# A change to a kernel

A Trainium2 kernel in raw Bass. Each change is traced through the code before it is run; then its result is given, and at the end why.

## The inputs

The reference program's inputs, by name, type and shape:

~~~text
x: float32 [8, 64, 224, 224]
L0_conv_W_id: float32 [64, 64, 3, 3]
L0_conv_b_id: float32 [64]
L0_conv_W_dl: float32 [64, 64]
L0_conv_b_dl: float32 [64]
L0_conv_W_al: float32 [64, 64]
L0_conv_b_al: float32 [64]
L0_conv_W1_low: float32 [4, 64]
L0_conv_W2_low: float32 [64, 4]
L0_conv_W_dh: float32 [192, 192]
L0_conv_b_dh: float32 [192]
L0_conv_W_ah: float32 [192, 192]
L0_conv_b_ah: float32 [192]
L0_conv_W1_high: float32 [12, 192]
L0_conv_W2_high: float32 [192, 12]
L0_conv_W_enc: float32 [64, 256, 3, 3]
L0_conv_b_enc: float32 [64]
~~~

## The kernel

This version passes the check below. Parts that the changes do not touch are left out, as marked.

~~~python
from contextlib import ExitStack
import numpy as np
import concourse.bass as bass
from concourse import mybir
ALU = mybir.AluOpType
ACT = mybir.ActivationFunctionType
AX = mybir.AxisListType
F32 = mybir.dt.float32
F16 = mybir.dt.float16
B, C, H, W = 8, 64, 224, 224
HW = H * W
G = 32
# ... lines 13 to 27 left out
ER = 8
NE = H // ER
EH = ER + 2
CH = 4
NTILE = W // 4
NI = 6
NODES = [0.0, 0.75, -0.75, 1.5, -1.5]
STEP = 0.75
VW = NI * NTILE
MN = CH * NTILE
EN = ER * W // 2
# ... lines 39 to 67 left out
def constants():
# ... lines 69 to 89 left out
    fw = fw.reshape(H, 2 * VW)
# ... lines 91 to 114 left out
    return {
        "fh": fh.reshape(2, HALF, NS1).transpose(1, 0, 2).astype(f),
        "fw": np.stack([fw_hi, fw_lo], 1).reshape(2, HALF, 2, 2 * VW).transpose(1, 0, 2, 3),
# ... lines 118 to 125 left out
def conv_preact(nc, t, out):
    x = t["x"]
    scratch = nc.dram_tensor("row_filtered", (2, HALF, H, P), F32, kind="Internal").ap()
    with ExitStack() as top:
# ... lines 130 to 133 left out
        ps = top.enter_context(nc.psum_tensor("ps", [P, 8, 512], F32))
        psum = [ps[:, i, :] for i in range(8)]
# ... lines 136 to 147 left out
        with ExitStack() as mid:
# ... lines 149 to 171 left out
            fw = carve(HALF, 2 * 2 * VW, F16, "w (h b n) -> w h b n", h=2, b=2)
# ... lines 173 to 181 left out
            d_even = carve(P, 2 * EH * VW, F16, "p (b r s n) -> p b r s n", b=2, r=EH, s=2)
            bw = carve(P, 2 * C, F16, "p (i e) -> p i e", i=4)
            records7 = carve(P, NREC * 6, F32, "p (n k) -> p n k", k=6)
            with ExitStack() as pre:
# ... lines 186 to 194 left out
                before_maps(nc, x, t, scratch, psum, sb, sem, rows, rows_out, step_in, xg, pool_of, spot, u_sum, mv, names, c3, partner, fw, halo, s_in,
                            s_hl, halo_hl, shared, spare, w_hi, w_lo, w_max, b_id, scale_row, bias_row, norm_all, u32, b32, even, inside,
                            e_max, einv)
            encoder(nc, x, t, scratch, rows_out, step_in, ps, psum, sb, sem, weff, u32, b32, bn, inside, e_max, einv, b_id, early, e_map, mv_all,
                    fw, s_in, s_hl, halo_hl, d_even, ab, bw, records7, scale_row, bias_row)
        main(nc, x, out, psum, sb, sem, early, e_map, partner, mv_all, norm_all, w_hi, w_lo, w_max)
def normalise(engine, signal, count, v, scale_row, bias_row):
    if v.shape[2] == 1:
        vs, vb = [v.rearrange(p, s=2) for p in ("w h r (s c) -> w (h r s) c", "w h r (s c) -> w (h r) (s c)")]
    elif v.shape[2] == CH:
# ... lines 205 to 213 left out
def before_maps(nc, x, t, scratch, psum, sb, sem, rows, rows_out, step_in, xg, pool_of, spot, u_sum, mv, names, c3, partner, fw, halo, s_in,
                s_hl, halo_hl, shared, spare, w_hi, w_lo, w_max, b_id, scale_row, bias_row, norm_all, u32, b32, even, inside, e_max, einv):
    with ExitStack() as s1:
# ... lines 217 to 308 left out
        FIRST = 24
        after = {"mean": 3, "variance": 9, "project": 15, "weigh": 23, "squeeze": 29, "excite": 33, "bias": 39,
                 "weights0": 45, "weights1": 49, "weights2": 53, "weights3": 57}
        stage_at = {n: s for s, n in after.items()}
        small, low_bank = psum[7], psum[6]
        with nc.Block() as block:
            @block.sync
            def _(sp):
# ... lines 317 to 321 left out
                def write(k):
# ... lines 323 to 326 left out
                    if k == 2:
                        first = FIRST
                        sp.dma_start(scratch[wc, :, 0:FIRST, :].rearrange("w r e -> w (r e)"),
                                     rows[hh][:, 0:FIRST, :, :].rearrange("w r s c -> w (r s c)")).then_inc(rows_first, 16)
# ... lines 331 to 376 left out
            def _(pe):
# ... lines 378 to 422 left out
                def bias():
                    pe.wait_ge(was_ready, 6)
                    for n in range(2):
                        cols = slice(CUT[n], CUT[n + 1])
                        o = psum[6 + n][0:1, 0:CUT[n + 1] - CUT[n]]
# ... lines 428 to 430 left out
                        if n == 0:
                            pe.matmul(psum[6][0:1, 4 * C:5 * C], c3["b_enc"][:, :], c3["ident"][0:C, :], start=False, stop=True)
                    mm.then_inc(e_done, 1)
                def weights(k):
                    sw, n = k // 2, k % 2
# ... lines 436 to 439 left out
                    for sh in range(2):
                        o = psum[4 + k][C * sh:C * sh + C, 0:CUT[n + 1] - CUT[n]]
                        sub = 2 * sh + sw
# ... lines 443 to 455 left out
                for k in range(4):
# ... lines 457 to 460 left out
                    for c in range(C):
# ... lines 462 to 468 left out
                        elif n >= 8:
                            pe.wait_ge(act_rows if n % 2 == 0 else dve_rows, (n - places) // 2 + 1)
                        o = psum[bank][0:HALF, :]
                        near, far = hh, 1 - hh
                        pe.matmul(o[:, 0:width], xg[g][:, near, c % CG, :], fh[:, near, first:first + width], start=True, stop=False)
                        far_out = last_rows(psum[bank][0:HALF, :], 0, reach)
# ... lines 475 to 479 left out
            def _(act):
# ... lines 481 to 492 left out
                def bias():
# ... lines 494 to 498 left out
                    for j, kx, v in ((0, 0, -1.0), (3, 2, -64 / 27)):
                        for n in range(2):
                            g = psum[6 + n][0:1, 0:CUT[n + 1] - CUT[n]].rearrange("p (y x e) -> p y x e", x=3, e=C)
# ... lines 502 to 506 left out
                for k in range(4):
# ... lines 508 to 510 left out
                    for c in range(0, C, 2):
# ... lines 512 to 514 left out
                        ps = psum[bank][0:HALF, 0:256]
# ... lines 516 to 534 left out
            def _(dve):
# ... lines 536 to 614 left out
                def bias():
                    dve.wait_ge(e_done, 1)
                    g = [psum[6 + n][0:1, 0:CUT[n + 1] - CUT[n]].rearrange("p (y x e) -> p y x e", x=3, e=C) for n in range(2)]
# ... lines 618 to 625 left out
                def weights(k, part):
                    sw, n = k // 2, k % 2
                    v = psum[4 + k][:, 0:CUT[n + 1] - CUT[n]]
# ... lines 629 to 632 left out
                    def node(i, w, p):
                        step(dve.scalar_tensor_tensor(u32[:, sw, i, ys, :], g[:, :, 1, :], p, w, ALU.mult, ALU.add))
                    if part == 0:
# ... lines 636 to 639 left out
                        step(dve.tensor_copy(u32[:, sw, 0, ys, :], g[:, :, 0, :]))
                        step(dve.scalar_tensor_tensor(s, g[:, :, 2, :], near * near, u32[:, sw, 0, ys, :], ALU.mult, ALU.add))
                    if part == 1:
                        step(dve.scalar_tensor_tensor(q, g[:, :, 2, :], far * far, u32[:, sw, 0, ys, :], ALU.mult, ALU.add))
                        dve.tensor_copy(u32[:, sw, NI - 1, ys, :], g[:, :, 2, :])
# ... lines 645 to 656 left out
                for k in range(4):
# ... lines 658 to 672 left out
                    for c in range(1, C, 2):
# ... lines 674 to 676 left out
                        ps = psum[bank][0:HALF, 0:256]
# ... lines 678 to 685 left out
                        done, now = len(todo) * (c // 2) // (C // 2), len(todo) * (c // 2 + 1) // (C // 2)
                        for g, cc in todo[done:now]:
                            measure(g, cc)
                        if k == LAST and stage_at.get(c) in stages:
                            stages[stage_at[c]]()
                        for j in range(4):
                            for part_no in range(4):
                                if k == LAST and c == after[f"weights{j}"] + 2 * part_no - (2 if part_no == 3 and j == 3 else 0):
                                    weights(j, part_no)
                    if k == 2:
                        for c in range(C // 2, C):
                            aggregate(c)
                dve.wait_ge(b32_in, 16)
                dve.wait_ge(emx_set, 1)
                step(dve.tensor_reduce(emx[0:6, 4:5], b32[0:6, :], AX.X, ALU.max, apply_absolute_value=True))
                dve.wait_ge(emax_part, 4)
                dve.tensor_reduce(emx[:, 5:6], emx[:, 0:5], AX.X, ALU.max).then_inc(emax_part, 1)
                dve.wait_ge(emax_all, 1)
                step(dve.tensor_scalar(emx[:, 5:6], emx[:, 6:7], 1e-30, None, ALU.max))
                dve.reciprocal(einv[:, :], emx[:, 5:6])
                for k in range(4):
                    dve.tensor_scalar(e_max[:, k:k + 1], emx[:, 5:6], 0.01 * STEP ** k, None, ALU.mult)
            @block.gpsimd
            def _(pool):
                pool.wait_ge(wmax_part, 1)
                pool.partition_all_reduce(wmx[:, 1:2], wmx[:, 0:1], P, bass.bass_isa.ReduceOp.max).then_inc(wmax_all, 1)
                pool.wait_ge(dch, 1)
                pool.wait_ge(var_ready, 1)
                pool.tensor_tensor(root[:, :], lane_var[:, :], mhalf[:, :], ALU.pow).then_inc(root_ready, 1)
                pool.wait_ge(row_ready, 3)
                pool.wait_ge(first_in, 96)
                normalise(pool, normal, 1, halo, scale_row, bias_row).then_inc(normal, 1)
                for u in range(2):
                    normalise(pool, normal, 3 + 2 * u, s_in[u], scale_row, bias_row).then_inc(normal, 1)
                pool.wait_ge(normal, 6)
                pool.wait_ge(s_high, 1)
                pool.tensor_tensor(halo_hl[:, :, 1, :], halo[:, :, 0, :], halo_hl[:, :, 0, :], ALU.subtract).then_inc(s_split, 1)
                for u in range(2):
                    pool.wait_ge(s_high, 2 + u)
                    pool.tensor_tensor(s_hl[u][:, :, :, 1, :].rearrange("w h r e -> w (h r) e"),
                                       s_in[u].rearrange("w h r e -> w (h r) e"),
                                       s_hl[u][:, :, :, 0, :].rearrange("w h r e -> w (h r) e"), ALU.subtract).then_inc(s_split, 1)
                pool.wait_ge(emax_part, 5)
                pool.partition_all_reduce(emx[:, 6:7], emx[:, 5:6], P, bass.bass_isa.ReduceOp.max)\
                    .then_inc(emax_all, 1)
def encoder(nc, x, t, scratch, rows_out, step_in, ps, psum, sb, sem, weff, u32, b32, bn, inside, e_max, einv, b_id, early, e_map, mv_all,
            fw, s_in, s_hl, halo_hl, d_even, ab, bw, records, scale_row, bias_row):
    with ExitStack() as s4:
        d = [d_even, sb(s4, "d_odd", [P, 2, EH, 2, VW], F16)]
        SH, CHR, CHN = SX // 2, CR // 2, 2 * NCH
        sx = [early[:, SH * i:SH * i + SH] for i in range(4)]
        pads_set = sem(s4, "pads_set")
        weights_high = sem(s4, "weights_high")
        weights_ready = sem(s4, "weights_ready")
        bchain = sem(s4, "bchain")
        normal = sem(s4, "normal4")
        s_ready = sem(s4, "s_ready4")
        s_high = sem(s4, "s_high")
        s_split = sem(s4, "s_split")
        gen_done = sem(s4, "gen_done")
        hi_done = sem(s4, "hi_done")
        lo_done = sem(s4, "lo_done")
        carried = sem(s4, "carried")
        conv_done = sem(s4, "conv_done")
        second_copied = sem(s4, "second_copied")
        ab_done = sem(s4, "ab_done")
        scaled = sem(s4, "scaled")
        pos_done = sem(s4, "pos_done")
        z_part = sem(s4, "z_part")
        z_done = sem(s4, "z_done")
        leaky_done = sem(s4, "leaky_done")
        map_done = sem(s4, "map_done")
        stat_in = [sem(s4, f"stat_in{i}") for i in range(4)]
        stat_used = sem(s4, "stat_used")
        aggregated = sem(s4, "aggregated7")
        FIRST = EH - 1
        NCK = CHN * LB
        CPS = 8
        NU = 2 * NE
        def fresh(step):
# ... lines 766 to 771 stand in the diff
            v = e_map[:, n * EN:(n + 1) * EN] if n < NE else early[:, (n - NE) * EN:(n - NE + 1) * EN]
            return v.rearrange("p (k n) -> p k n", k=4)
        def z_of(step):
            return part_of(step + 2)
        def side_of(step):
            return part_of(step + 3)
        LATE = (ROWS - 2 * SX) // EN
        with nc.Block() as block:
            @block.sync
            def _(sp):
                def load(u):
                    if u == HALF // CH - 1:
                        sp.wait_ge(rows_out[1], 32)
                    sp.wait_ge(s_split, u - 3)
                    for wc in range(2):
                        sp.dma_start(s_in[u % 2][:, wc, 0:rows_of(u), :].rearrange("w r e -> w (r e)"),
                                     scratch[wc, :, CH * u + 1:CH * u + 1 + rows_of(u), :].rearrange("w r e -> w (r e)"))\
                          .then_inc(step_in[u % 2], 16)
                def load_stats(k):
                    if k >= NCK:
                        return
                    if k >= 4:
                        sp.wait_ge(stat_used, k - 3)
                    j, c = k // CHN, k % CHN
                    for s in range(2):
                        sp.dma_start(sx[k % 4][C * s:C * s + C, :],
                                     x[j + 1, :, s * HALF + c * CHR:s * HALF + c * CHR + CHR, :].rearrange("c h w -> c (h w)"))\
                          .then_inc(stat_in[k % 4], 16)
                sp.wait_ge(rows_out[0], 32)
                for k in range(2):
                    load_stats(k)
                for u in (4, 5):
                    load(u)
                for k in range(2, 4):
                    load_stats(k)
                for step in range(NE):
                    for i in range(CPS):
                        if i in (1, CPS - 1) and 2 * step + 6 + i // 2 // 3 < NU:
                            load(2 * step + 6 + i // 2 // 3)
                        if step:
                            load_stats(CPS * (step - 1) + 4 + i)
# ... lines 813 to 826 stand in the diff
                        for k, (a, b) in enumerate(((0, 0), (0, 1), (1, 0))):
                            v = fw[:, 0, b, sw * VW:sw * VW + VW]
                            pe.matmul(tiles(o)[:, :, 0:15], lhs[:, 0, a, :], tiles(v)[:, :, 0:15], start=False, stop=False)
                            mm = pe.matmul(both(o), lhs[:, 0, a, :], both(v), start=False, stop=(k == 2))
                    mm.then_inc(gen_done, 1)
                def add_bias(o, i, row):
                    j, v = (0, 1, 2, None, None, 3)[i], 1 if i == NI - 1 else 0
                    parts = [(0, 1, 0), (1, 4, 1)] if row == 0 else [(0, 3, 1), (3, 4, 2)] if row == H - 4 else [(0, 4, 1)]
                    for a, b, kind in parts:
                        m = inside[:, kind:kind + 1, v, :].broadcast_to((P, b - a, NTILE))
                        mm = pe.matmul(o[:, a * NTILE:b * NTILE], bw[:, j, :], m, start=False, stop=(b == 4))
                    return mm
                def conv(step, bank, pair):
                    n = step % 2
                    for place, i in enumerate(pair):
                        o = [psum[bank][C * s:C * s + C, MN * place:MN * place + MN] for s in range(2)]
                        pieces = [(a, b, sw, ky) for a, b in ((0, 0), (0, 1), (1, 0)) for sw in range(2) for ky in range(3)]
                        biased = i not in (3, 4)
                        for k, (a, b, sw, ky) in enumerate(pieces):
                            for s in range(2):
                                r = 4 * s + ky
                                mm = pe.matmul(o[s], weff[a][:, sw, i, ky, :], d[n][:, b, r:r + 4, sw, NTILE * i:NTILE * i + NTILE],
                                               start=(k == 0), stop=(k == len(pieces) - 1 and not biased))
                        if biased:
                            for s in range(2):
                                mm = add_bias(o[s], i, ER * step + 4 * s)
                    return mm
                gen(0, halo_hl)
                for k in range(ER):
                    gen(1 + k, s_hl[k // CH][:, :, k % CH, :, :])
                pe.wait_ge(pads_set, 3)
                pe.wait_ge(weights_ready, 2)
                for step in range(NE):
                    for k in range(fresh(step)):
                        u = 2 * step + 2 + k // CH
                        if k % CH == 0:
                            pe.wait_ge(s_split, u - 1)
                        gen(tile_of(step, k), s_hl[u % 2][:, :, k % CH, :, :])
                    pe.wait_ge(lo_done, FIRST + ER * step - (step == NE - 1))
                    if step == NE - 1:
                        pe.wait_ge(pads_set, 4)
# ... lines 868 to 873 stand in the diff
                        pe.wait_ge(z_done, step)
                    conv(step, 4, (0, 5)).then_inc(conv_done, 1)
            @block.scalar
# ... lines 877 to 883 stand in the diff
                    act.wait_ge(gen_done, CH * (u - 1) + 1)
                    act.copy(s_hl[u % 2][:, :, :, 0, :].rearrange("w h r e -> w (h r) e"),
                             s_in[u % 2].rearrange("w h r e -> w (h r) e")).then_inc(s_high, 1)
                def put(step):
                    act.wait_ge(leaky_done, step + 1)
                    o = e_map[:, step * EN:(step + 1) * EN].rearrange("p (n k) -> p k n", k=4)
                    for k in range(4):
                        ins = act.activation(o[:, k, :], z_of(step)[:, k, :], ACT.Identity, scale=e_max[:, k:k + 1], bias=b_id[:, 0:1])
                    ins.then_inc(map_done, 1)
                def scale(step):
                    act.wait_ge(ab_done, step + 1)
                    if step == LATE - 4:
                        act.wait_ge(rows_out[1], 32)
                    if step == NE - 3:
                        act.wait_ge(stat_used, NCK)
                    if step:
                        act.wait_ge(leaky_done, step)
                    side = side_of(step)
                    for k in (3, 1, 2):
                        ins = act.activation(side[:, k, :], ab[:, k % 2, 1, :], ACT.Copy, scale=2.0 ** k)
                    ins.then_inc(scaled, 1)
                def positive(step):
                    act.wait_ge(z_done, step + 1)
                    act.activation(side_of(step), z_of(step), ACT.Relu, scale=99.0).then_inc(pos_done, 1)
                def copy_second(step):
                    act.wait_ge(conv_done, 2 * step + 1)
                    if step:
                        act.wait_ge(z_part, step)
                    act.copy(ab[:, 1, :, :], ps[:, 5:7, MN:2 * MN]).then_inc(second_copied, 1)
                for k in range(FIRST):
                    hi(k, 0, 1 + k)
                    if k == 1:
                        act.activation(weff[0].rearrange("p s i y e -> p (s i y e)"), u32.rearrange("p s i y e -> p (s i y e)"),
                                       ACT.Identity, scale=einv[:, 0:1]).then_inc(weights_high, 1)
                    if k == 5:
                        split_hi(2)
                split_hi(3)
                for step in range(NE):
                    m = (step + 1) % 2
                    if step:
                        act.wait_ge(conv_done, 2 * step)
                    for k in range(fresh(step)):
                        hi(tile_of(step, k), m, 2 + k)
                        if step and k == 2:
                            scale(step - 1)
                        if k == 4 and 2 * step + 4 < NU:
                            split_hi(2 * step + 4)
                        if step and k == 6:
                            positive(step - 1)
                    if step == NE - 1:
                        scale(step - 1)
                        positive(step - 1)
                    if step + 1 < NE:
                        act.wait_ge(lo_done, FIRST + ER * step)
                        act.copy(d[m][:, :, 0:2, :, :].rearrange("p a r s w -> p a (r s w)"),
                                 d[step % 2][:, :, ER:EH, :, :].rearrange("p a r s w -> p a (r s w)")).then_inc(carried, 1)
                    if 2 * step + 5 < NU:
                        split_hi(2 * step + 5)
                    copy_second(step)
                    if step:
                        put(step - 1)
                scale(NE - 1)
                positive(NE - 1)
                put(NE - 1)
            @block.vector
# ... lines 949 to 955 stand in the diff
                    k, i = j // 2, j % 2
                    if k >= NCK:
                        return
                    if i == 0 and k % CHN == 0 and k:
                        dve.wait_ge(aggregated, k // CHN)
                    if i == 0:
                        dve.wait_ge(stat_in[k % 4], 32 * (k // 4) + 32)
                    ins = dve.bn_stats(records[:, 2 * (k % CHN) + i, :], sx[k % 4][:, i * NT:i * NT + NT])
                    if i == 1:
                        ins.then_inc(stat_used, 1)
                        if k % CHN == CHN - 1:
                            dve.wait_ge(stat_used, k + 1)
                            dve.bn_aggr(mv_all[:, k // CHN, :], records[:, :, :].rearrange("p a b -> p (a b)")).then_inc(aggregated, 1)
                def pairs(step):
                    dve.wait_ge(second_copied, step + 1)
                    dve.tensor_tensor(ab[:, 0, :, :], ps[:, 5:7, 0:MN], ab[:, 1, :, :], ALU.add)
                    ins = dve.tensor_tensor(ab[:, 1, :, :], ps[:, 5:7, 0:MN], ab[:, 1, :, :], ALU.subtract)
                    ins.then_inc(ab_done, 1)
                def outer(step):
                    dve.wait_ge(z_part, step + 1)
                    dve.wait_ge(conv_done, 2 * step + 2)
                    z = z_of(step)
                    dve.tensor_tensor(z[:, 0, :], psum[4][:, 0:MN], z[:, 0, :], ALU.add)
                    dve.tensor_tensor(z[:, 3, :], psum[4][:, MN:2 * MN], z[:, 3, :], ALU.add).then_inc(z_done, 1)
                for a in range(2):
                    dve.memset(d[0][:, a, 0, :, :], 0.0).then_inc(pads_set, 1)
                dve.memset(bw[:, :, :], 0.0).then_inc(pads_set, 1)
                for k in range(FIRST):
                    lo(k, 0, 1 + k)
                    if k == 1:
                        dve.wait_ge(weights_high, 1)
                        dve.scalar_tensor_tensor(weff[1].rearrange("p s i y e -> p (s i y e)"), u32.rearrange("p s i y e -> p (s i y e)"),
                                                 einv[:, 0:1], weff[0].rearrange("p s i y e -> p (s i y e)"), ALU.mult, ALU.subtract)\
                           .then_inc(weights_ready, 1)
                dve.tensor_scalar(bn[0:6, :], b32[0:6, :], einv[0:6, 0:1], None, ALU.mult).then_inc(bchain, 1)
                dve.wait_ge(pads_set, 3)
                dve.wait_ge(bchain, 1)
                dve.tensor_copy(bw[0:6, :, :].rearrange("p i e -> p (i e)"), bn[0:6, :]).then_inc(bchain, 1)
                dve.wait_ge(bchain, 2)
                dve.tensor_tensor(bw[32:38, :, :].rearrange("p i e -> p (i e)"), bn[0:6, :],
                                  bw[0:6, :, :].rearrange("p i e -> p (i e)"), ALU.subtract).then_inc(weights_ready, 1)
                for step in range(NE):
                    m = (step + 1) % 2
                    if step and step + 1 < NE:
                        dve.wait_ge(conv_done, 2 * step)
                    if step == NE - 2:
                        dve.memset(d[m][:, :, EH - 1, :, :], 0.0).then_inc(pads_set, 1)
                    now = 16 * (step - 1)
                    for k in range(fresh(step)):
                        lo(tile_of(step, k), m, 2 + k)
                        if step and k % 2 == 1:
                            stat(now)
                            now += 1
                        if step and k == 5:
                            outer(step - 1)
                    if step == NE - 1:
                        outer(step - 1)
                    while step and now < 16 * step - 3:
                        stat(now)
                        now += 1
                    pairs(step)
                    while step and now < 16 * step:
                        stat(now)
                        now += 1
                outer(NE - 1)
            @block.gpsimd
            def _(pool):
                def normal_rows(u):
                    pool.wait_ge(step_in[u % 2], 32 * (u // 2))
                    normalise(pool, normal, u - 1, s_in[u % 2][:, :, 0:rows_of(u), :], scale_row, bias_row).then_inc(s_ready, 1)
                def split_lo(u):
                    pool.wait_ge(s_high, u - 1)
                    pool.tensor_tensor(s_hl[u % 2][:, :, :, 1, :].rearrange("w h r e -> w (h r) e"),
                                       s_in[u % 2].rearrange("w h r e -> w (h r) e"),
                                       s_hl[u % 2][:, :, :, 0, :].rearrange("w h r e -> w (h r) e"), ALU.subtract).then_inc(s_split, 1)
                def inner(step):
                    pool.wait_ge(ab_done, step + 1)
                    if step:
                        pool.wait_ge(leaky_done, step)
                    if step == LATE - 3:
# ... lines 1036 to 1066 left out
def main(nc, x, out, psum, sb, sem, early, e_map, partner, mv_all, norm_all, w_hi, w_lo, w_max):
    with ExitStack() as s5:
# ... lines 1069 to 1110 left out
        with nc.Block() as block:
# ... lines 1112 to 1169 left out
            def _(dve):
# ... lines 1171 to 1183 left out
                def read_out(i, b):
                    n, p, slot = NB * i + b, b % 2, slot_of(b)
                    dve.wait_ge(stored[p], 64 * (n // 2 if isinstance(n, int) else 7 * i + b // 2) + 64)
                    for g in range(2):
                        dve.wait_ge(tiles, 2 * n + g + 5)
                        for r in range(2):
                            for k in range(2):
                                o, lanes = slice(C * k, C * k + C), slice(C * r, C * r + C)
                                c = (1 + 4 * k + 2 * g) * W
                                dve.scalar_tensor_tensor(stage[p][o, r, g, :], psum[4 * p + 2 * g + r][o, 0:NT], w_max[lanes, 0:1],
# ... lines 1194 to 1211 left out
                step(dve.tensor_copy(quad[:, 1:4, :, :].rearrange("p a j b -> p a (j b)"),
                                     psum[7][:, 0:6 * LB].rearrange("p (a n) -> p a n", a=3)))
# ... lines 1214 to 1241 left out
            def _(pe):
                def conv(n, p):
# ... lines 1244 to 1247 left out
                    for g in range(2):
                        for j, (w, v, t) in enumerate(pieces):
                            ky, kx = t // 3, t % 3
                            for r in range(2):
                                lanes = slice(C * r, C * r + C)
                                for k in range(2):
                                    y = 4 * k + 2 * g + ky
                                    mm = pe.matmul(psum[4 * p + 2 * g + r][C * k:C * k + C, 0:NT], w[lanes, t, :],
                                                   v[lanes, y:y + 2, kx:kx + W], start=(j == 0), stop=(j == len(pieces) - 1))
                        mm.then_inc(tiles, 1)
                for k in range(3):
                    mm = pe.matmul(psum[7][:, 2 * LB * k:2 * LB * k + 2 * LB], partner[:, k, :],
# ... lines 1260 to 1317 left out
~~~

## The check

Each version is built for the chip and then run in the instruction-level simulator with its race detector on. The run must end, and the outputs must be finite and agree with the reference within bounds. A version can fail by a data race, a semaphore race, a deadlock, NaN or inf, wrong values, a read of memory that it has not written, or a refusal by the build. The simulator fills memory that was never written with NaN and refuses most reads of bytes that still belong to an earlier tile.

## Change 1, to the kernel above

~~~diff
--- before.py
+++ after.py
@@ -766,6 +766,9 @@
             return 0 if step == NE - 1 else ER - 1 if step == NE - 2 else ER
         def tile_of(step, k):
             return FIRST + ER * step + k
+        def banks_of(tile):
+            k = tile if tile < FIRST else (tile - FIRST) % ER
+            return (0, 2, 5)[k % 3]
         def rows_of(u):
             return CH - 1 if u == NU - 1 else CH
         def part_of(n):
@@ -813,14 +816,19 @@
             @block.tensor
             def _(pe):
                 def gen(tile, lhs):
-                    if tile >= 2:
+                    k = tile if tile < FIRST else (tile - FIRST) % ER
+                    if k >= 3:
+                        pe.wait_ge(lo_done, tile - 2)
+                    elif k == 2 and tile >= FIRST + ER:
+                        pe.wait_ge(ab_done, (tile - FIRST) // ER)
+                    elif tile >= FIRST:
                         pe.wait_ge(lo_done, tile - 1)
                     for sw in range(2):
                         def tiles(v):
                             return v.rearrange("p (i t) -> p i t", i=NI)
                         def both(v):
                             return tiles(v)[:, :, 2:NTILE].rearrange("p i (h t) -> p i h t", h=2)[:, :, :, 13:27]
-                        o = psum[2 * (tile % 2) + sw][:, 0:VW]
+                        o = psum[banks_of(tile) + sw][:, 0:VW]
                         for k, (a, b) in enumerate(((0, 0), (0, 1), (1, 0))):
                             v = fw[:, 1, b, sw * VW:sw * VW + VW]
                             pe.matmul(tiles(o)[:, :, 15:NTILE], lhs[:, 1, a, :], tiles(v)[:, :, 15:NTILE], start=(k == 0), stop=False)
@@ -868,6 +876,7 @@
                     if step:
                         pe.wait_ge(carried, step)
                         pe.wait_ge(ab_done, step)
+                    pe.wait_ge(lo_done, tile_of(step, min(6, fresh(step))))
                     conv(step, 5, (1, 2))
                     conv(step, 6, (3, 4)).then_inc(conv_done, 1)
                     if step:
@@ -877,7 +886,7 @@
             def _(act):
                 def hi(tile, slot, r):
                     act.wait_ge(gen_done, tile + 1)
-                    q = 2 * (tile % 2)
+                    q = banks_of(tile)
                     act.copy(d[slot][:, 0, r, :, :], ps[:, q:q + 2, 0:VW]).then_inc(hi_done, 1)
                 def split_hi(u):
                     act.wait_ge(s_ready, u - 1)
@@ -949,7 +958,7 @@
             def _(dve):
                 def lo(tile, slot, r):
                     dve.wait_ge(hi_done, tile + 1)
-                    q = 2 * (tile % 2)
+                    q = banks_of(tile)
                     dve.tensor_tensor(d[slot][:, 1, r, :, :], ps[:, q:q + 2, 0:VW], d[slot][:, 0, r, :, :], ALU.subtract)\
                        .then_inc(lo_done, 1)
                 def stat(j):
~~~

### Trace

1. The hunks in order.
 - Hunk 1: new helper `banks_of(tile)`, giving PSUM base bank 0, 2 or 5.
 - Hunk 2: the waits in `gen` (`lo_done`, `ab_done`) and its output bank.
 - Hunk 3: in PE's step loop, a new `pe.wait_ge(lo_done, tile_of(step, min(6, fresh(step))))` before the two convs into banks 5 and 6.
 - Hunk 4: ACT `hi` reads from `banks_of(tile)`.
 - Hunk 5: DVE `lo` reads from the same base.
 - Shapes are unchanged, and no allocation or semaphore is added.

2. Numbers. H = 224 and ER = 8, so NE = 28; EH = 10, so FIRST = 9. VW = 6·56 = 336 fp32 = 1344 bytes, inside one 2 KiB bank. `fresh` gives 8 for steps 0 to 25, 7 for step 26 and 0 for step 27. The tiles number 9 + 26·8 + 7 = 224, that is 0 to 223. `tile_of(step, k)` = 9 + 8·step + k.

3. Bank map. Tiles 0 to 8 take 0,2,5,0,2,5,0,2,5. Each later step takes 0,2,5,0,2,5,0,2 for k = 0 to 7. PE writes base and base+1; `hi` and `lo` read `q:q + 2`. The three users agree. Base 5 means banks 5 and 6, which conv also writes and which `copy_second` and `pairs` read. Bank 4 belongs to `conv(step, 4, (0, 5))` and `outer`, and no tile takes it.

4. Is each bank free when `gen` overwrites it?
 - For k >= 3 the last owner is tile-3. `lo_done >= tile - 2` says tiles through tile-3 are subtracted. `lo` itself waits for `hi_done, tile + 1`, so ACT's read is covered too.
 - Tile 9 (k=0) takes bank 0, last held by tile 6, and waits for 8, so tiles through 7 are done. Tile 10 takes bank 2, last held by tile 7, and waits for 9. Tile 11 takes bank 5, last held by tile 8, and waits for 10.
 - In a middle step, say 5, tile 49 takes bank 0 from tile 47 (k=6 of step 4) and waits for 48, so tile 47 is done. Tile 50 takes bank 2 from tile 48 and waits for 49.
 - Tiles 0 to 2 start with no wait, on three different pairs of banks with no earlier user in this block.

5. k = 2 of steps 1 and later waits only for `ab_done`. Tile 51 waits for 5, which is the increment of `pairs(4)`. `pairs(4)` reads `ps[:, 5:7, 0:MN]`, and before that waits for `second_copied` 5, so ACT's read of columns MN to 2·MN is finished. The two tensor_tensor instructions of `pairs` both read banks 5 and 6, and the increment sits on the second. ScalarE and VectorE queues are strict FIFO according to the Trainium skill's PSUM page, and the first read streams ahead of the second. The previous gen tile there, k=5 of step 4, was settled before conv of step 4 by the new wait. The reuse is ordered.

6. Does the `ab_done` wait form a cycle? `pairs(s-1)` needs `copy_second(s-1)`, which needs `conv_done` 2(s-1)+1. PE issues that conv before any gen of step s. Before `copy_second(s-1)` ACT runs `split_hi(2s+3)`, which needs `gen_done` 4(2s+2)+1 = 8s+9. That is tiles through 8s+8 = `tile_of(s-1, 7)`, issued already. `z_part` s-1 comes from the pool's inner of step s-2, whose lines are partly left out, but its visible inputs are from earlier steps. The printed lines give no cycle here.

7. Does the conv in banks 5 and 6 start after tile k=5 was read? At step 0 the new wait asks for `tile_of(0, 6)` = 15, so tiles 0 to 14 are done, and tile 14 is k=5. At step 13 it asks for 119, so tiles through 118 = k=5 of step 13. Tiles k=6 and 7 lie in banks 0 to 3, clear of the conv. DVE reaches `lo` k=5 before `outer(step-1)`. These waits are met. At step 26, fresh is 7: min(6, 7) = 6, `tile_of(26, 6)` = 223, so tiles through 222. The total is 224, so this too is met.

8. Step 27: `fresh(27)` = 0, min(6, 0) = 0, and `tile_of(27, 0)` = 9 + 216 = 225. Can `lo_done` reach 225? The printed increment is in `lo`, one per call. DVE calls it 9 times before the loop, then `fresh(step)` times per step: 9 + 208 + 7 + 0 = 224. The older line just above, `pe.wait_ge(lo_done, FIRST + ER * step - (step == NE - 1))`, asks for 224 at step 27. It subtracts exactly the row that step 26 lacks. The new line lacks that subtraction. Another increment in the unseen pool lines would spoil every count by tile, and nothing printed suggests one.

9. Consequence: PE stops at step 27 before `conv(27, 5, (1, 2))`. `conv_done` stays at 2·27 = 54. ACT's `copy_second(27)` waits for 55, DVE's `pairs(27)` waits for `second_copied` 28, and the pool's `inner` of step 27 waits for `ab_done` 28. No engine can raise `lo_done`, as DVE's `lo` calls are all finished by then.

10. Accumulation flags: `start=(k == 0)` in a gen clears the bits of the whole bank, now also in banks 5 and 6. No conv group is open there at that time, since the convs of one step in banks 5 and 6 are complete before `ab_done`. A conv group opens with `start=(k == 0)` after the gens of its step are read. Values are unharmed.

11. Weighing: bank reuse is ordered on all printed paths, for k=2 through `ab_done` and for conv through the new wait in steps 0 to 26. The last trip asks for 225 of a semaphore that ends at 224. That holds on every schedule, so the forecast is a hang in the encoder's last step, before any output check.

Verdict before the run: it deadlocks (chance of passing: 3 in 100).

### Result

The version deadlocked.

~~~text
DeadlockException: Deadlock detected!
simulate(): machine quiescent with 42 timeline(s) still parked — deadlock:
  core 0 I-13396: parked on SemWait { wait: SyncWait { sync_type: semaphore, id: 169, ant_name: Some("lo_done"), wait_mode: sem_ge_imm, wait_value: Some(225), wait_reg: None }, receive_overhead_ns: 29 }
  core 0 I-1341
~~~

## Trying a fix

Step 8 found it. The message's `lo_done` with wait value 225 is `tile_of(27, 0)` in the added PE wait, while the `lo` calls end at 224. The added line must subtract `(step == NE - 1)`, as the older wait does. The message is cut at `I-1341`.

~~~diff
--- before.py
+++ after.py
@@ -877,5 +877,5 @@
                         pe.wait_ge(carried, step)
                         pe.wait_ge(ab_done, step)
-                    pe.wait_ge(lo_done, tile_of(step, min(6, fresh(step))))
+                    pe.wait_ge(lo_done, tile_of(step, min(6, fresh(step))) - (step == NE - 1))
                     conv(step, 5, (1, 2))
                     conv(step, 6, (3, 4)).then_inc(conv_done, 1)
~~~

At step 27 the wait becomes 225 - 1 = 224, which the last `lo` call reaches; steps 0 to 26 keep their counts. Tile 222, the last that banks 5 and 6 hold, is read by count 223, so the last convs stay ordered. The remaining risk is a fault in bank reuse or in the later block that the hang hid. The printed waits show none, so a pass is likely. Chance of passing: 94 in 100.

The patched version passed the check.

The run confirms that PE gets past step 27 and that the values agree in the simulator; the patched version was not run on a chip. The patch cures the fault: 224 is what the older wait already asks for at step 27, so the new line adds no order there and gives up no overlap. Bank reuse passed as a whole, and no run tested a hunk alone. The printed code shows no other place to mend.

## Why change 1 failed

The rule comes from the code: a wait may not exceed the total of its increments. Before the change the older wait's `- (step == NE - 1)` kept to it, since `tile_of` assumes 8 tiles in each earlier step while step 26 makes 7. A chip was not run, but the wait could not be met there either; the Trainium skill's page on debugging hangs lists unsatisfiable semaphore waits as a cause of hangs.

The trace in hindsight. The forecast was right. Step 8 decided it, and step 9 followed it to the parked engines.

Step 10 is false in one phrase: the conv group opens "after the gens of its step are read". The wait reaches 6 tiles of the step, k = 0 to 5; k = 6 and 7 may still be unread, in banks 0 to 3, as step 7 says. The conclusion on flags stands.

Step 6 rested in part on left-out lines of the pool's `inner`, and step 8 assumed that no left-out line raises `lo_done`. The reported deadlock bears out the latter. The patched version keeps the same waits for steps 0 to 26 and passes, which settles for the simulator the doubts on bank reuse and cycles.

To carry over. When a wait is added inside a step loop with a count computed from a tile index, work out its value for the short and empty last steps and compare it with the total of all increments. An existing wait that carries a last-step correction shows where the plain formula overshoots.
